# A change to a kernel

A Trainium2 kernel in Tile for eight cores. Each change is traced through the code before it is run; then its result is given, and at the end why.

## The inputs

From the reference program:

~~~python
kernel_name = 'mk_adaln_ffn_d1_seqx_r8_a5725b'
~~~

The reference program's inputs, by name, type and shape, before any split over the cores:

~~~text
x: bfloat16 [32, 128, 128]
cond_1024: bfloat16 [32, 128]
L0_cond_Wx: bfloat16 [128, 512]
L0_cond_Wh: bfloat16 [128, 512]
L0_cond_b: bfloat16 [512]
L0_ffn_norm_weight: bfloat16 [128]
L0_ffn_router_w: bfloat16 [8, 128]
L0_ffn_sw1: bfloat16 [128, 512]
L0_ffn_sb1: bfloat16 [512]
L0_ffn_sw2: bfloat16 [512, 128]
L0_ffn_sb2: bfloat16 [128]
L0_ffn_ew1: bfloat16 [8, 128, 512]
L0_ffn_eb1: bfloat16 [8, 512]
L0_ffn_ew2: bfloat16 [8, 512, 128]
L0_ffn_eb2: bfloat16 [8, 128]
~~~

## The kernel

This version passes the check below.

~~~python
import numpy as np
import ml_dtypes
import concourse.bass as bass
from concourse import mybir
from concourse.kernels.custom_comms.mesh import tile_mesh_allgather_device
ACT = mybir.ActivationFunctionType
ALU = mybir.AluOpType
F32, BF16, F16, I32 = mybir.dt.float32, mybir.dt.bfloat16, mybir.dt.float16, mybir.dt.int32
B, T = 4, 128
K = 8
TOL = 2.0 ** -9
E, H, D, C = 8, 512, 128, 4
def input_shard_spec():
    cores = ("core_a", "core_b", "hbm")
    return {"x": (cores, None, None), "cond_1024": (cores, None)}
def kernel(tc, ins, outs):
    nc = tc.nc
    x, out = ins["x"], outs[0]
    pe, act, dve, pool, sp = nc.tensor, nc.scalar, nc.vector, nc.gpsimd, nc.sync
    with tc.sbuf_pool(name="const", bufs=1) as cp, \
            tc.sbuf_pool(name="work", bufs=2) as wp, \
            tc.sbuf_pool(name="h1p", bufs=3) as hp, \
            tc.psum_pool(name="pb", bufs=6) as pb, \
            tc.psum_pool(name="pm", bufs=2) as pm:
        act.preload_act_table_set("sigmoid_and_others")
        xr = cp.tile([128, 2, 2, D], BF16, name="xr")
        xf = x[:, :, :].flatten().rearrange("(a p f) -> p a f", a=2, p=128)
        sp.dma_start(out=xr[:].rearrange("p a j d -> p a (j d)"), in_=xf)
        wx = cp.tile([128, 512], BF16, name="wx")
        act.dma_start(out=wx[:], in_=ins["L0_cond_Wx"][:, :])
        ident_d = nc.inline_tensor(np.eye(128, dtype=ml_dtypes.bfloat16), name="ident")
        ident = cp.tile([128, 128], BF16, name="identity")
        sp.dma_start(out=ident[:], in_=ident_d[:, :])
        wh = cp.tile([128, 512], BF16, name="wh")
        act.dma_start(out=wh[:], in_=ins["L0_cond_Wh"][:, :])
        selv = np.zeros((4, 4, T), np.float32)
        for row, slot in enumerate((0, 1, 3, 2)):
            selv[row, slot] = 2.0 if slot == 2 else 1.0
        sel_d = nc.inline_tensor(selv.reshape(4, -1).astype(ml_dtypes.bfloat16), name="sel")
        sel = cp.tile([128, 4, T], BF16, name="sel_t")
        brow = cp.tile([128, 128], BF16, name="brow")
        pool.memset(sel[:], 0.0)
        pool.memset(brow[:], 0.0)
        sp.dma_start(out=sel[0:4].rearrange("p g t -> p (g t)"), in_=sel_d[:, :])
        act.dma_start(out=brow[0:4, :], in_=ins["L0_cond_b"][:].rearrange("(g d) -> g d", g=4))
        cond = cp.tile([B, D], BF16, name="cond")
        sp.dma_start(out=cond[:], in_=ins["cond_1024"][:, :])
        w1 = cp.tile([128, E + 1, H], BF16, name="w1")
        sp.dma_start(out=w1[:, 0:E, :], in_=ins["L0_ffn_ew1"][:, :, :].rearrange("e d h -> d e h"))
        sp.dma_start(out=w1[:, E, :], in_=ins["L0_ffn_sw1"][:, :])
        w2 = cp.tile([128, E + 1, C, D], BF16, name="w2")
        sp.dma_start(out=w2[:, 0:E], in_=ins["L0_ffn_ew2"][:, :, :].rearrange("e (p c) o -> p e c o", c=C))
        sp.dma_start(out=w2[:, E], in_=ins["L0_ffn_sw2"][:, :].rearrange("(p c) o -> p c o", c=C))
        b1b = cp.tile([128, E + 1, C], BF16, name="b1b")
        sp.dma_start(out=b1b[:, 0:E], in_=ins["L0_ffn_eb1"][:, :].rearrange("e (p c) -> p e c", c=C))
        sp.dma_start(out=b1b[:, E], in_=ins["L0_ffn_sb1"][:].rearrange("(p c) -> p c", c=C))
        b2 = cp.tile([E + 1, D], BF16, name="b2")
        sp.dma_start(out=b2[0:E, :], in_=ins["L0_ffn_eb2"][:, :])
        sp.dma_start(out=b2[E:E + 1, :], in_=ins["L0_ffn_sb2"][:].rearrange("(a o) -> a o", a=1))
        rw = cp.tile([E, D], BF16, name="rw")
        sp.dma_start(out=rw[:], in_=ins["L0_ffn_router_w"][:, :])
        nwb = cp.tile([128, 1], BF16, name="nwb")
        sp.dma_start(out=nwb[:], in_=ins["L0_ffn_norm_weight"][:].rearrange("(p a) -> p a", a=1))
        wxg = cp.tile([128, 128], BF16, name="wxg")
        dve.tensor_scalar(wxg[:], wx[:, 384:512], 2.0, None, ALU.mult)
        whg = cp.tile([128, 128], BF16, name="whg")
        dve.tensor_scalar(whg[:], wh[:, 384:512], 2.0, None, ALU.mult)
        whn = cp.tile([128, 512], BF16, name="whn")
        dve.tensor_scalar(whn[:, 0:384], wh[:, 0:384], -1.0, None, ALU.mult)
        dve.tensor_scalar(whn[:, 384:512], wh[:, 384:512], -2.0, None, ALU.mult)
        wxs = [wx[:, 0:128], wx[:, 128:256], wxg[:], wx[:, 256:384]]
        whs = [wh[:, 0:128], wh[:, 128:256], whg[:], wh[:, 256:384]]
        whm = [whn[:, 0:128], whn[:, 128:256], whn[:, 384:512], whn[:, 256:384]]
        xT = cp.tile([128, B, T], BF16, name="xT")
        for a in range(2):
            xps = pm.tile([128, 2, 128], BF16, name="xps", tag="m")
            for j in range(2):
                pe.transpose(xps[:, j, :], xr[:, a, j, :], ident[:])
            dve.tensor_copy(xT[:, 2 * a:2 * a + 2, :].rearrange("d b (q j) -> d j (b q)", j=2), xps[:])
        cps = pm.tile([128, B], BF16, name="cps", tag="m")
        pe.transpose(cps[:], cond[:], ident[0:B, 0:B])
        hs = [cp.tile([128, B, T + 1], F16, name=f"hs{u}") for u in range(2)]
        pool.memset(hs[0][:], 0.0)
        for u in range(2):
            dve.tensor_copy(hs[u][:, :, 0], cps[:])
        bank = []
        for b in range(B):
            bk = pb.tile([128, 4, T], F32, name="bank", tag="z")
            bank.append(bk)
            pe.matmul(bk[:], brow[:], sel[:], start=True, stop=False, skip_group_check=True)
            for g in range(4):
                pe.matmul(bk[:, g, :], wxs[g], xT[:, b, :], start=False, stop=False, skip_group_check=True)
            for g in range(4):
                pe.matmul(bk[:, g, 0:1], whs[g], hs[0][:, b, 0:1], start=False, stop=True, skip_group_check=True)
        for k in range(K):
            old, new = hs[k % 2], hs[(k + 1) % 2]
            for b in range(B):
                with tc.high_priority(offset=200):
                    bk = bank[b]
                    gt = wp.tile([128, 4, T], F32, name=f"gt{b}")
                    act.activation(gt[:], bk[:], ACT.Sigmoid)
                    if k + 1 < K:
                        n = 1 if k == 0 else T
                        for g in range(4):
                            pe.matmul(bk[:, g, 0:n], whm[g], old[:, b, 0:n], start=False, stop=True,
                                      skip_group_check=True)
                    u = wp.tile([128, T], F32, name=f"u{b}")
                    dve.scalar_tensor_tensor(u[:], gt[:, 2, :], 0.5, gt[:, 0, :], ALU.subtract, ALU.mult)
                    cc = wp.tile([128, T], F32, name=f"cc{b}")
                    dve.tensor_tensor_scan(cc[:], gt[:, 1, :], u[:], 0.0, ALU.mult, ALU.add)
                    th = wp.tile([128, T], F32, name=f"th{b}")
                    act.activation(th[:], cc[:], ACT.Tanh, scale=2.0)
                    dve.tensor_tensor(new[:, b, 1:T + 1], gt[:, 3, :], th[:], ALU.mult)
                    if k + 1 < K:
                        for g in range(4):
                            pe.matmul(bk[:, g, :], whs[g], new[:, b, 0:T], start=False, stop=True,
                                      skip_group_check=True)
        hfin, hlast = hs[K % 2], hs[(K - 1) % 2]
        rps = pm.tile([128, E], BF16, name="rps", tag="m")
        pe.transpose(rps[:], rw[:], ident[0:E, 0:E])
        rT = cp.tile([128, E], BF16, name="rT")
        dve.tensor_copy(rT[:], rps[:])
        b1 = cp.tile([128, E + 1, C], F32, name="b1")
        pool.tensor_copy(b1[:], b1b[:])
        nws = cp.tile([128, 1], F32, name="nws")
        pool.tensor_scalar(nws[:], nwb[:], float(np.sqrt(128.0)), None, ALU.mult)
        ones = cp.tile([128, 128], BF16, name="ones")
        pool.memset(ones[:], 1.0)
        mhalf = cp.tile([128, 2], F32, name="mhalf")
        pool.memset(mhalf[:], -0.5)
        res = cp.tile([128, 2, 2, D], BF16, name="res")
        def two(a):
            return a.rearrange("p (b t) -> p b t", b=2)
        def norm_router(pr, t=""):
            t = t + str(pr)
            hsrc = hfin[:, 2 * pr:2 * pr + 2, 1:T + 1]
            sq = cp.tile([128, 256], BF16, name="sq" + t)
            dve.tensor_tensor(two(sq[:]), hsrc, hsrc, ALU.mult)
            sps = pm.tile([128, 2], F32, name="sps", tag="m")
            for j in range(2):
                pe.matmul(sps[:, j:j + 1], sq[:, j::2], ones[:, 0:1], start=True, stop=True)
            ssum = cp.tile([128, 2], F32, name="ssum" + t)
            dve.tensor_scalar(ssum[:], sps[:], 128 * 1e-8, None, ALU.add)
            rtok = cp.tile([128, 2], F16, name="rtok" + t)
            pool.tensor_tensor(rtok[:], ssum[:], mhalf[:], ALU.pow)
            rs = pm.tile([128, 256], F32, name="rs", tag="m")
            for j in range(2):
                pe.matmul(rs[:, j::2], rtok[:, j:j + 1].broadcast_to([128, 128]), ident[:],
                          start=True, stop=True)
            hn = cp.tile([128, 256], F16, name="hn" + t)
            dve.scalar_tensor_tensor(two(hn[:]), hsrc, nws[:], two(rs[:]), ALU.mult, ALU.mult)
            lps = pm.tile([128, 2, E], F32, name="lps", tag="m")
            for j in range(2):
                pe.matmul(lps[:, j, :], hn[:, j::2], rT[:], start=True, stop=True)
            prob = cp.tile([128, 2, E], F32, name="prob" + t)
            act.activation(prob[:], lps[:], ACT.Sigmoid)
            m8 = cp.tile([128, 2, 8], F32, name="m8" + t)
            for j in range(2):
                dve.max(m8[:, j, :], prob[:, j, :])
            den = cp.tile([128, 2], F32, name="den" + t)
            dve.scalar_tensor_tensor(den[:], m8[:, :, 0], 1e-6, m8[:, :, 1], ALU.add, ALU.add)
            rden = cp.tile([128, 2], F32, name="rden" + t)
            dve.reciprocal(rden[:], den[:])
            dve.memset(m8[:, :, 2:8], -1.0)
            rest = cp.tile([128, 2, E], F32, name="rest" + t)
            for j in range(2):
                dve.match_replace(rest[:, j, :], m8[:, j, :], prob[:, j, :], 0.0)
            comb = cp.tile([128, 2, E], F32, name="comb" + t)
            dve.tensor_tensor(comb[:], prob[:], rest[:], ALU.subtract)
            dve.tensor_tensor(comb[:], comb[:], rden[:].unsqueeze(2).broadcast_to([128, 2, E]), ALU.mult)
            comb9 = cp.tile([128, 2, E + 1], BF16, name="comb9" + t)
            dve.memset(comb9[:, :, E:E + 1], 1.0)
            dve.tensor_copy(comb9[:, :, 0:E], comb[:])
            cT = pm.tile([E + 1, 256], BF16, name="cT", tag="m")
            for j in range(2):
                pe.transpose(cT[:, 128 * j:128 * j + 128], comb9[:, j, :], ident[:])
            combT = cp.tile([E + 1, 256], BF16, name="combT" + t)
            dve.tensor_copy(combT[:], cT[:])
            return hn, comb, combT
        nr = [norm_router(0), norm_router(1)]
        def ffn(pr, hn, comb, combT, t=""):
            acc = cp.tile([128, 2, D], F32, name=f"acc{t}{pr}")
            order = [0, 1, 2, E, 3, 4, 5, 6, 7]
            for ei, e in enumerate(order):
                h1 = hp.tile([128, C, 256], BF16, name="h1")
                for cc in range(2):
                    z = pb.tile([128, 2, 256], F32, name="z", tag="z")
                    for u in range(2):
                        c = 2 * cc + u
                        pe.matmul(z[:, u, :], w1[:, e, c::C], hn[:], start=True, stop=True)
                    for u in range(2):
                        c = 2 * cc + u
                        if c < 2 or (c == 2 and ei % 3 != 2):
                            act.activation(h1[:, c, :], z[:, u, :], ACT.Relu, bias=b1[:, e, c:c + 1])
                        else:
                            dve.tensor_scalar(h1[:, c, :], z[:, u, :], b1[:, e, c:c + 1], 0.0, ALU.add, ALU.max)
                o = pb.tile([128, 2, D], F32, name="o", tag="z")
                for j in range(2):
                    for c in range(C):
                        pe.matmul(o[:, j, :], h1[:, c, j::2], w2[:, e, c, :], start=(c == 0),
                                  stop=(c == C - 1 and e != E))
                    if e == E:
                        pe.matmul(o[:, j, :], combT[:, 128 * j:128 * j + 128], b2[:], start=False, stop=True)
                if e == E:
                    dve.tensor_tensor(acc[:], o[:], acc[:], ALU.add)
                else:
                    for j in range(2):
                        dst = res[:, pr, j, :] if e == order[-1] else acc[:, j, :]
                        dve.scalar_tensor_tensor(dst, o[:, j, :], comb[:, j, e:e + 1],
                                                 xr[:, pr, j, :] if e == 0 else acc[:, j, :], ALU.mult, ALU.add)
        for pr in range(2):
            ffn(pr, *nr[pr])
        diff = cp.tile([128, B * T], F32, name="diff")
        good = cp.tile([128, B * T], BF16, name="good")
        d3 = diff[:].rearrange("p (b t) -> p b t", b=B)
        pool.tensor_tensor(d3, hfin[:, :, 1:T + 1], hlast[:, :, 1:T + 1], ALU.subtract)
        pool.tensor_tensor(diff[:], diff[:], diff[:], ALU.mult)
        pool.tensor_scalar(good[:], diff[:], TOL * TOL, None, ALU.is_le)
        cnt = pm.tile([1, B * T], F32, name="cnt", tag="m")
        pe.matmul(cnt[:], ones[:, 0:1], good[:], start=True, stop=True)
        tot = cp.tile([1, 1], F32, name="tot")
        dve.reduce_sum(tot[:], cnt[:], axis=mybir.AxisListType.X)
        flag = cp.tile([1, 1], I32, name="flag")
        dve.tensor_scalar(flag[:], tot[:], float(128 * B * T) - 0.5, None, ALU.is_lt)
        _, (bad,) = nc.values_load_multi_w_load_instructions(flag[0:1, 0:1], min_val=0, max_val=1)
        with tc.If(bad > 0):
            hst = cp.tile([128, B], F16, name="hst")
            cst = cp.tile([128, B], F32, name="cst")
            dve.tensor_copy(hst[:], hfin[:, :, 0])
            dve.memset(cst[:], 0.0)
            with tc.For_i(0, T, 1) as t:
                bk = pm.tile([128, 4, B], F32, name="bk", tag="m")
                pe.matmul(bk[:], brow[:], sel[:, :, 0:B], start=True, stop=False, skip_group_check=True)
                for g in range(4):
                    pe.matmul(bk[:, g, :], wxs[g], xT[:, :, bass.ds(t, 1)], start=False, stop=False,
                              skip_group_check=True)
                    pe.matmul(bk[:, g, :], whs[g], hst[:], start=False, stop=True, skip_group_check=True)
                sg = wp.tile([128, 4, B], F32, name="sgf")
                act.activation(sg[:], bk[:], ACT.Sigmoid)
                gg = wp.tile([128, B], F32, name="ggf")
                dve.tensor_scalar(gg[:], sg[:, 2, :], 2.0, -1.0, ALU.mult, ALU.add)
                dve.tensor_tensor(gg[:], gg[:], sg[:, 0, :], ALU.mult)
                dve.tensor_tensor(cst[:], cst[:], sg[:, 1, :], ALU.mult)
                dve.tensor_tensor(cst[:], cst[:], gg[:], ALU.add)
                act.activation(gg[:], cst[:], ACT.Tanh)
                dve.tensor_tensor(hst[:], gg[:], sg[:, 3, :], ALU.mult)
                pool.tensor_copy(hfin[:, :, bass.ds(t + 1, 1)].rearrange("p b a -> p (b a)"), hst[:])
            for pr in range(2):
                ffn(pr, *norm_router(pr, "f"), "f")
        every = cp.tile([128, 8, 512], BF16, name="every")
        tile_mesh_allgather_device(tc, every[:], res[:].rearrange("p a j d -> p (a j d)"), "R p f -> S p R f",
                                   replica_groups=[list(range(8))])
        of = out[:, :, :].flatten().rearrange("(r p f) -> p r f", r=16, p=128)
        ev = every[:].rearrange("p r (a f) -> p (r a) f", a=2)
        for u, eng in enumerate((sp, act)):
            eng.dma_start(out=of[:, 8 * u:8 * u + 8], in_=ev[:, 8 * u:8 * u + 8])
~~~

## The check

Each version is built for the chip and then run in the instruction-level simulator with its race detector on. The run must end, and the outputs must be finite and agree with the reference within bounds. A version can fail by a data race, a semaphore race, a deadlock, NaN or inf, wrong values, a read of memory that it has not written, or a refusal by the build. The simulator fills memory that was never written with NaN and refuses most reads of bytes that still belong to an earlier tile. Tile gives a tile its slot at its first write; tiles of one tag take their slots in the order in which the code first writes them, while other ready work may be reordered; a deadlock over slots is found when the kernel is built. The race detector takes semaphore waits and drains, with what follows from them, as order. Queue order serves between TensorE's matmuls and transposes, except in the row-tile case below; on another engine it does not order a compute instruction's write after an earlier compute instruction's read, whatever the distance. It also counts as data races, when nothing orders them, two engines on one PSUM bank and 32-partition quadrant, reads included; two matmuls from different row tiles of one tiling mode into one bank and quadrant; and two Pool instructions in which different Q7 cores both read or both write the same 16 partitions, the cores being counted from each operand's start partition. A wait on an engine's compute instruction covers its earlier compute instructions. Most reads of SBUF or PSUM bytes last written under another tensor's name are refused, padding included.

## Change 1, to the kernel above

~~~diff
--- before.py
+++ after.py
@@ -8,6 +8,7 @@
 F32, BF16, F16, I32 = mybir.dt.float32, mybir.dt.bfloat16, mybir.dt.float16, mybir.dt.int32
 B, T = 4, 128
 K = 8
+U_POOL = (2, 3)
 TOL = 2.0 ** -9
 E, H, D, C = 8, 512, 128, 4
 def input_shard_spec():
@@ -20,8 +21,7 @@
     with tc.sbuf_pool(name="const", bufs=1) as cp, \
             tc.sbuf_pool(name="work", bufs=2) as wp, \
             tc.sbuf_pool(name="h1p", bufs=3) as hp, \
-            tc.psum_pool(name="pb", bufs=6) as pb, \
-            tc.psum_pool(name="pm", bufs=2) as pm:
+            tc.psum_pool(name="pb", bufs=8) as pb:
         act.preload_act_table_set("sigmoid_and_others")
         xr = cp.tile([128, 2, 2, D], BF16, name="xr")
         xf = x[:, :, :].flatten().rearrange("(a p f) -> p a f", a=2, p=128)
@@ -73,11 +73,11 @@
         whm = [whn[:, 0:128], whn[:, 128:256], whn[:, 384:512], whn[:, 256:384]]
         xT = cp.tile([128, B, T], BF16, name="xT")
         for a in range(2):
-            xps = pm.tile([128, 2, 128], BF16, name="xps", tag="m")
+            xps = pb.tile([128, 2, 128], BF16, name="xps", tag="z")
             for j in range(2):
                 pe.transpose(xps[:, j, :], xr[:, a, j, :], ident[:])
             dve.tensor_copy(xT[:, 2 * a:2 * a + 2, :].rearrange("d b (q j) -> d j (b q)", j=2), xps[:])
-        cps = pm.tile([128, B], BF16, name="cps", tag="m")
+        cps = pb.tile([128, B], BF16, name="cps", tag="z")
         pe.transpose(cps[:], cond[:], ident[0:B, 0:B])
         hs = [cp.tile([128, B, T + 1], F16, name=f"hs{u}") for u in range(2)]
         pool.memset(hs[0][:], 0.0)
@@ -92,31 +92,35 @@
                 pe.matmul(bk[:, g, :], wxs[g], xT[:, b, :], start=False, stop=False, skip_group_check=True)
             for g in range(4):
                 pe.matmul(bk[:, g, 0:1], whs[g], hs[0][:, b, 0:1], start=False, stop=True, skip_group_check=True)
-        for k in range(K):
+        def sweep(k, b, off):
             old, new = hs[k % 2], hs[(k + 1) % 2]
-            for b in range(B):
-                with tc.high_priority(offset=200):
-                    bk = bank[b]
-                    gt = wp.tile([128, 4, T], F32, name=f"gt{b}")
-                    act.activation(gt[:], bk[:], ACT.Sigmoid)
-                    if k + 1 < K:
-                        n = 1 if k == 0 else T
-                        for g in range(4):
-                            pe.matmul(bk[:, g, 0:n], whm[g], old[:, b, 0:n], start=False, stop=True,
-                                      skip_group_check=True)
-                    u = wp.tile([128, T], F32, name=f"u{b}")
-                    dve.scalar_tensor_tensor(u[:], gt[:, 2, :], 0.5, gt[:, 0, :], ALU.subtract, ALU.mult)
-                    cc = wp.tile([128, T], F32, name=f"cc{b}")
-                    dve.tensor_tensor_scan(cc[:], gt[:, 1, :], u[:], 0.0, ALU.mult, ALU.add)
-                    th = wp.tile([128, T], F32, name=f"th{b}")
-                    act.activation(th[:], cc[:], ACT.Tanh, scale=2.0)
-                    dve.tensor_tensor(new[:, b, 1:T + 1], gt[:, 3, :], th[:], ALU.mult)
-                    if k + 1 < K:
-                        for g in range(4):
-                            pe.matmul(bk[:, g, :], whs[g], new[:, b, 0:T], start=False, stop=True,
-                                      skip_group_check=True)
+            with tc.high_priority(offset=off):
+                bk = bank[b]
+                gt = wp.tile([128, 4, T], F32, name=f"gt{b}")
+                act.activation(gt[:], bk[:], ACT.Sigmoid)
+                if k + 1 < K:
+                    n = 1 if k == 0 else T
+                    for g in range(4):
+                        pe.matmul(bk[:, g, 0:n], whm[g], old[:, b, 0:n], start=False, stop=True,
+                                  skip_group_check=True)
+                u = wp.tile([128, T], F32, name=f"u{b}")
+                ue = pool if b in U_POOL else dve
+                ue.scalar_tensor_tensor(u[:], gt[:, 2, :], 0.5, gt[:, 0, :], ALU.subtract, ALU.mult)
+                cc = wp.tile([128, T], F32, name=f"cc{b}")
+                dve.tensor_tensor_scan(cc[:], gt[:, 1, :], u[:], 0.0, ALU.mult, ALU.add)
+                th = wp.tile([128, T], F32, name=f"th{b}")
+                act.activation(th[:], cc[:], ACT.Tanh, scale=2.0)
+                dve.tensor_tensor(new[:, b, 1:T + 1], gt[:, 3, :], th[:], ALU.mult)
+                if k + 1 < K:
+                    for g in range(4):
+                        pe.matmul(bk[:, g, :], whs[g], new[:, b, 0:T], start=False, stop=True,
+                                  skip_group_check=True)
+        for pr in range(2):
+            for k in range(K):
+                for b in (2 * pr, 2 * pr + 1):
+                    sweep(k, b, 400)
         hfin, hlast = hs[K % 2], hs[(K - 1) % 2]
-        rps = pm.tile([128, E], BF16, name="rps", tag="m")
+        rps = pb.tile([128, E], BF16, name="rps", tag="z")
         pe.transpose(rps[:], rw[:], ident[0:E, 0:E])
         rT = cp.tile([128, E], BF16, name="rT")
         dve.tensor_copy(rT[:], rps[:])
@@ -136,20 +140,20 @@
             hsrc = hfin[:, 2 * pr:2 * pr + 2, 1:T + 1]
             sq = cp.tile([128, 256], BF16, name="sq" + t)
             dve.tensor_tensor(two(sq[:]), hsrc, hsrc, ALU.mult)
-            sps = pm.tile([128, 2], F32, name="sps", tag="m")
+            sps = pb.tile([128, 2], F32, name="sps", tag="z")
             for j in range(2):
                 pe.matmul(sps[:, j:j + 1], sq[:, j::2], ones[:, 0:1], start=True, stop=True)
             ssum = cp.tile([128, 2], F32, name="ssum" + t)
             dve.tensor_scalar(ssum[:], sps[:], 128 * 1e-8, None, ALU.add)
             rtok = cp.tile([128, 2], F16, name="rtok" + t)
-            pool.tensor_tensor(rtok[:], ssum[:], mhalf[:], ALU.pow)
-            rs = pm.tile([128, 256], F32, name="rs", tag="m")
+            pow_inst.append(pool.tensor_tensor(rtok[:], ssum[:], mhalf[:], ALU.pow))
+            rs = pb.tile([128, 256], F32, name="rs", tag="z")
             for j in range(2):
                 pe.matmul(rs[:, j::2], rtok[:, j:j + 1].broadcast_to([128, 128]), ident[:],
                           start=True, stop=True)
             hn = cp.tile([128, 256], F16, name="hn" + t)
             dve.scalar_tensor_tensor(two(hn[:]), hsrc, nws[:], two(rs[:]), ALU.mult, ALU.mult)
-            lps = pm.tile([128, 2, E], F32, name="lps", tag="m")
+            lps = pb.tile([128, 2, E], F32, name="lps", tag="z")
             for j in range(2):
                 pe.matmul(lps[:, j, :], hn[:, j::2], rT[:], start=True, stop=True)
             prob = cp.tile([128, 2, E], F32, name="prob" + t)
@@ -171,12 +175,13 @@
             comb9 = cp.tile([128, 2, E + 1], BF16, name="comb9" + t)
             dve.memset(comb9[:, :, E:E + 1], 1.0)
             dve.tensor_copy(comb9[:, :, 0:E], comb[:])
-            cT = pm.tile([E + 1, 256], BF16, name="cT", tag="m")
+            cT = pb.tile([E + 1, 256], BF16, name="cT", tag="z")
             for j in range(2):
                 pe.transpose(cT[:, 128 * j:128 * j + 128], comb9[:, j, :], ident[:])
             combT = cp.tile([E + 1, 256], BF16, name="combT" + t)
             dve.tensor_copy(combT[:], cT[:])
             return hn, comb, combT
+        pow_inst = []
         nr = [norm_router(0), norm_router(1)]
         def ffn(pr, hn, comb, combT, t=""):
             acc = cp.tile([128, 2, D], F32, name=f"acc{t}{pr}")
@@ -213,10 +218,13 @@
         diff = cp.tile([128, B * T], F32, name="diff")
         good = cp.tile([128, B * T], BF16, name="good")
         d3 = diff[:].rearrange("p (b t) -> p b t", b=B)
-        pool.tensor_tensor(d3, hfin[:, :, 1:T + 1], hlast[:, :, 1:T + 1], ALU.subtract)
+        dinst = pool.tensor_tensor(d3, hfin[:, :, 1:T + 1], hlast[:, :, 1:T + 1], ALU.subtract)
+        tc.add_manual_dep(dinst.ins, pow_inst[1].ins.name,
+                          mybir.DependencyInfo(mybir.DependencyClass.NoSync, mybir.DependencyReason.DATA),
+                          reason="the check yields to the norm")
         pool.tensor_tensor(diff[:], diff[:], diff[:], ALU.mult)
         pool.tensor_scalar(good[:], diff[:], TOL * TOL, None, ALU.is_le)
-        cnt = pm.tile([1, B * T], F32, name="cnt", tag="m")
+        cnt = pb.tile([1, B * T], F32, name="cnt", tag="z")
         pe.matmul(cnt[:], ones[:, 0:1], good[:], start=True, stop=True)
         tot = cp.tile([1, 1], F32, name="tot")
         dve.reduce_sum(tot[:], cnt[:], axis=mybir.AxisListType.X)
@@ -229,7 +237,7 @@
             dve.tensor_copy(hst[:], hfin[:, :, 0])
             dve.memset(cst[:], 0.0)
             with tc.For_i(0, T, 1) as t:
-                bk = pm.tile([128, 4, B], F32, name="bk", tag="m")
+                bk = pb.tile([128, 4, B], F32, name="bk", tag="z")
                 pe.matmul(bk[:], brow[:], sel[:, :, 0:B], start=True, stop=False, skip_group_check=True)
                 for g in range(4):
                     pe.matmul(bk[:, g, :], wxs[g], xT[:, :, bass.ds(t, 1)], start=False, stop=False,
~~~

### Trace

1. The hunks, in order.
 - `U_POOL = (2, 3)`: a new module constant.
 - Pools: `pb` goes from 6 to 8 buffers and `pm` (2 buffers) is gone.
 - `xps`, `cps`: moved to `pb`, tag `z`.
 - Sweep: becomes `sweep(k, b, off)`. The loop order becomes pair, k, b within the pair, and the offset becomes 400. The `u` step runs on Pool for b = 2, 3.
 - `rps`, `sps`, `rs`, `lps`, `cT`: moved to tag `z`.
 - `pow_inst` collects the pow instructions.
 - `dinst` and `add_manual_dep`: a NoSync edge between the `diff` subtract and `pow_inst[1]`.
 - `cnt` and the loop's `bk`: moved to tag `z`.

2. PSUM space. Before, 6 + 2 = 8 slots of one bank; now 8. The largest `z` tile is `[128, 4, T]` F32 = 4 * 128 * 4 = 2048 bytes, one bank. Eight banks of 2 KiB are all that the Trainium skill gives per partition, so the pool fits exactly. The SBUF tiles keep their shapes and names, so their total does not grow.

3. Slots of tag `z` in code order: `xps`(0), `xps`(1), `cps`, bank 0..3, `rps`, `sps`, `rs`, `lps`, `cT` of norm 0, the same four of norm 1, then `z`, `z`, `o` for each expert, then `cnt`. Could this order close a cycle?
 - The first eight tiles take eight slots without waiting. `xps` is released by the copies to `xT`, and `cps` by two copies into `hs`. Neither needs a later `z` tile.
 - The four banks live until the Sigmoid of k = 7 for their b. Everything in `sweep` writes `gt`, `u`, `cc`, `th`, `hs` and the existing banks; it makes no new `z` tile. So the banks' release depends on no later slot.
 - `sps` of norm 0 takes the first freed slot. Its inputs are `hfin[:, 0:2, 1:T+1]`, written by pair 0 at k = 7.
 - `sps` of norm 1 waits for pair 1's sweeps, and the `z` tiles of `ffn(0, ...)` queue behind it. That costs time only.
 - In the expert loop each `z` is released by Relu or `tensor_scalar` into `h1`, and `o` by the accumulation. `o` needs `h1`, whose `z` tiles come before it. Three tiles per trip rotate over eight slots.
 No cycle appears.

4. Bytes under the right name. Each tile moved into a recycled bank writes what is read.
 - `xps`: two transposes write both `[:, j, :]` halves, 512 bytes, and the copy reads those.
 - `cps`: 128 by 4, fully written. `rps`: 128 by 8, fully written.
 - `sps`: columns 0 and 1. `rs`: `j::2` for j = 0, 1 covers 256 columns. `lps`: both j. `cT`: 9 partitions by 256, both halves.
 - `cnt`: 1 by 512 from a single matmul.
 - `bk` in the loop: the `brow` matmul covers all 16 columns with `start=True`.
 No read goes past these regions.

5. Accumulate bits in recycled banks. By the Trainium skill's PSUM page, a first matmul with its flag clears the bits of the whole bank on the quadrants that it writes. Could a stale bit survive into a bank tile? `pe.matmul(bk[:], brow[:], sel[:], start=True, ...)` writes 128 partitions and 512 columns, so it clears all and then sets all. The later `start=False` matmuls then add. In `sps`, `rs`, `lps` and `z`, the j = 1 matmul's clear touches only bits, and the j = 0 columns are never added to afterwards. In `o`, the j = 0 group ends before the j = 1 group begins in TensorE order. Closed.

6. The reordered sweep by hand. `hs[0]` is zeroed whole, then column 0 of both buffers is written from `cps`.
 - k = 0, b = 0: Sigmoid reads bank 0. `whm` with n = 1 removes the column 0 term that the setup added. `new` = `hs[1]` gets columns 1..128, and `whs` adds `hs[1][:, 0, 0:128]`, all written.
 - k = 1: `old` = `hs[1]`, 0:128, is subtracted exactly as it was added; `new` = `hs[0]`.
 - k = 7: `old` = `hs[1]`, `new` = `hs[0]`, with no matmuls. `hfin` = `hs[0]` and `hlast` = `hs[1]`.
 Pair 1 repeats this on b = 2, 3, with other rows of `hs` and other banks. Nothing in one b reads another b, so pair-major order leaves every value as it was.

7. Does `whm` overwrite bank b while the Sigmoid reads it? Tile orders same-tile accesses of ACT and TensorE, and two live tiles never share a bank. The `whs` writes of `new` follow the `dve.tensor_tensor` that makes it. DVE rewrites `hs[k % 2]` two sweeps later; the `whm` matmul that reads it is a recorded reader, so the write waits.

8. The new Pool operation: `ue.scalar_tensor_tensor(u[:], gt[:, 2, :], 0.5, gt[:, 0, :], ALU.subtract, ALU.mult)`.
 - Memory: `gt` and `u` come from `wp`, in SBUF. The banks are read only by ACT, so the rule that GpSimd cannot touch PSUM is met.
 - Partitions: all three operands start at 0 with 128 partitions, so each Q7 core stays on its own 16, as do the other Pool instructions. No two cores meet.
 - Legality: the Trainium skill does not say that this operation exists on Pool, nor that it does not. Pool already runs `tensor_scalar` and `tensor_tensor` in F32 here. The operation is plain elementwise work, so a refusal is possible but has no printed ground.

9. Synchronisation around that `u`. Pool reads `gt` after ACT, and the DVE scan reads `u` after Pool; both are RAW dependencies that Tile tracks. With two slots per name, the k = 2 write of `u2` waits for the scan of k = 0. The k = 2 Sigmoid into `gt2` waits for all accessors of k = 0: the Pool operation, the scan and the product. Semaphores are all generated by Tile.

10. Names and the manual edge. `pow_inst = []` is bound after the `def` but before `nr = [norm_router(0), norm_router(1)]`, so the closure finds it. Index 1 is norm 1's pow. The fallback appends entries later, which changes nothing.
 - Both ends are on Pool, so a NoSync edge is queue order.
 - If the subtract follows the pow: the pow needs `ssum` and norm 1, none of which needs `diff`.
 - If the edge ran the other way, the subtract needs only `hfin` and `hlast`, from the sweeps. No cycle either way.
 The subtract's real data wait on `hs` is still tracked separately. Whether the returned object has `.ins` is not printed; the call matches the described signature.

11. The fallback block. `bk` in the dynamic loop now shares `pb` with the experts' tiles. Each trip writes it, and Sigmoid releases it. `cnt` was read by `reduce_sum` before the flag that decides the branch. `ffn(..., "f")` follows in code order. The `If` block uses no tile of tag `z` made before it, so all eight slots can be free for it.

12. Priority. Offset 400 only moves ready work. The sweeps still wait on `xT`, the weights and `hs`, and allocate only their own `wp` tags, in code order. No inversion over a slot arises.

13. Weighing. Slots, banks, bits, values and waits close. The riskiest new access is Pool's read of `gt` and write of `u`; it closes by `gt = wp.tile(...)` in SBUF, partition start 0 and tracked dependencies. What remains is a refusal of `scalar_tensor_tensor` on Pool or of the manual edge, possible only through unseen builder rules. The forecast is a pass.

Verdict before the run: it passes the check (chance of passing: 80 in 100).

### Result

The version was refused by the build.

~~~text
ValueError: I-465: Engine Pool is invalid for TensorScalarPtr instruction. Must be DVE. A scalar_tensor_tensor runs only on the Vector engine (DVE), and the compiler refuses the program. Use nc.vector.scalar_tensor_tensor
~~~

## Trying a fix

The message refuses a `scalar_tensor_tensor` on Pool and names DVE as the only engine for it. The change brings this about with `ue = pool if b in U_POOL else dve` and `ue.scalar_tensor_tensor(u[:], ...)`: with `U_POOL = (2, 3)`, the calls for b = 2 and b = 3 go to Pool. The first is built in the pair 1 sweep at k = 0; pair 0 takes `dve`. Every other `scalar_tensor_tensor` printed is already on `dve`. A repair has to form (gt[:, 2] - 0.5) * gt[:, 0] on Pool without that instruction. Sending both b back to DVE would also build, but would undo what `U_POOL` is for. Pool already carries `tensor_scalar` and `tensor_tensor` here, so the product splits into a subtract into `u` and an in-place multiply by `gt[:, 0, :]`.

~~~diff
--- before.py
+++ after.py
@@ -105,6 +105,9 @@
                                   skip_group_check=True)
                 u = wp.tile([128, T], F32, name=f"u{b}")
-                ue = pool if b in U_POOL else dve
-                ue.scalar_tensor_tensor(u[:], gt[:, 2, :], 0.5, gt[:, 0, :], ALU.subtract, ALU.mult)
+                if b in U_POOL:
+                    pool.tensor_scalar(u[:], gt[:, 2, :], 0.5, None, ALU.subtract)
+                    pool.tensor_tensor(u[:], u[:], gt[:, 0, :], ALU.mult)
+                else:
+                    dve.scalar_tensor_tensor(u[:], gt[:, 2, :], 0.5, gt[:, 0, :], ALU.subtract, ALU.mult)
                 cc = wp.tile([128, T], F32, name=f"cc{b}")
                 dve.tensor_tensor_scan(cc[:], gt[:, 1, :], u[:], 0.0, ALU.mult, ALU.add)
~~~

Both replacements are kinds of instruction that Pool already runs in this kernel. Operands are F32 in SBUF from partition 0, so each Q7 core keeps its own 16 partitions. The in-place multiply resembles that of `diff`, and Tile tracks the dependency through `u`. No tile is added. The remaining risk is what the refusal hid: the manual edge with its `.ins` names, and the shared tag `z` around the fallback loop. A pass is more likely than not. Chance of passing: 82 in 100.

The patched version passed the check.

The run confirms that the build accepts the split product and that the merged `pb` pool and the manual edge pass with it; the patched version was not run on a chip. The patch cures the fault. Pool still forms `u` for b = 2 and 3, but in two instructions instead of one, the second waiting on the first through `u`. No part of the change is given up, and no other printed place needs mending.

## Why change 1 failed

The rule that decides the case comes from the build's message: this instruction belongs to the Vector engine alone. Memory space, dtype, partitions and ordering play no part in the refusal. Before the change, the line for `u` was protected because it called `dve` directly for every b.

On a chip. The build refuses this version, so no program exists and nothing reaches a chip.

The trace in hindsight. Step 8 went wrong. It quoted the right line and asked about legality, then let it go with "The operation is plain elementwise work, so a refusal is possible but has no printed ground." That assumed that an engine which runs two elementwise instructions runs a third of another kind. The printed code gave a warning: every `scalar_tensor_tensor` in the passing kernel is on `dve`, while the printed `pool` lines call only `memset`, `tensor_copy`, `tensor_scalar` and `tensor_tensor`. The change was the first use on Pool. That did not prove a refusal, but it left the legality of the instruction there unsettled.

Step 13 named the right remaining risk and ranked it too low. Its other suspect, the manual edge, stands unchanged in the patched version, which passed.

Step 7 also miscounts, without effect on the verdict. The buffer that sweep k reads as `old`, `hs[k % 2]`, is the `new` of sweep k + 1, so DVE rewrites it one sweep later, not two; the write still waits for the recorded `whm` read.

To carry over. When a change moves an instruction to another engine, check that this very instruction is legal there; that the engine runs `tensor_tensor` and `tensor_scalar` says nothing about `scalar_tensor_tensor`, which the build accepts only on the Vector engine.
